# Layer-0 attention schedule: second-half score maxima moved into the first-half mixing steps, which switch to single-bank PSUM tiles

A Trainium2 kernel in raw Bass, reviewed for correctness before it was run.

## The reference

~~~python
import numpy as np
import jax
import jax.numpy as jnp
def _softmax(x, axis=-1):
    return jax.nn.softmax(x, axis=axis)
def _gelu(x):
    return jax.nn.gelu(x, approximate=True)
def _silu(x):
    return jax.nn.silu(x)
def _sigmoid(x):
    return jax.nn.sigmoid(x)
def _layernorm(x, axis=-1, eps=1e-05):
    m = jnp.mean(x, axis=axis, keepdims=True)
    v = jnp.var(x, axis=axis, keepdims=True)
    return (x - m) / jnp.sqrt(v + eps)
def _scatter_add(tgt, idx, src, axis=0):
    return tgt.at[idx].add(src)
def _segment_sum(src, seg, n):
    return jax.ops.segment_sum(src, seg, n)
kernel_name = 'mk_conv_attn_hybrid_d2_conv_nchw512_r2_d289b2'
def setup_inputs(seed: int=0):
    np.random.seed(seed)
    _w = jnp.asarray
    def _rec_inputs():
        import jax
        import jax.numpy as jnp
        _gk = jax.random.key(seed)
        x = -0.0002928 + 1 * jax.random.normal(jax.random.fold_in(_gk, 1), (8, 256, 32, 32), jnp.float32)
        return x
    x = _rec_inputs()
    def _L0_conv_setup():
        import jax, jax.numpy as jnp
        import numpy as np
        import math
        GROUPS = 32
        EPS = 1e-05
        N_HEADS = 8
        def group_norm(x, w, b):
            B, C, T = x.shape
            xg = x.reshape(B, GROUPS, C // GROUPS * T)
            mu = xg.mean(axis=-1, keepdims=True)
            var = xg.var(axis=-1, keepdims=True)
            xn = ((xg - mu) * jax.lax.rsqrt(var + EPS)).reshape(B, C, T)
            return xn * w[None, :, None] + b[None, :, None]
        key = jax.random.key(seed)
        ks = jax.random.split(key, 7)
        C = 256
        return {'x': jax.random.normal(ks[0], (8, C, 32, 32), dtype=jnp.float32), 'norm_w': jax.random.normal(ks[1], (C,), dtype=jnp.float32), 'norm_b': jax.random.normal(ks[2], (C,), dtype=jnp.float32), 'qkv_w': jax.random.normal(ks[3], (3 * C, C), dtype=jnp.float32) * 0.02, 'qkv_b': jax.random.normal(ks[4], (3 * C,), dtype=jnp.float32) * 0.02, 'proj_w': jax.random.normal(ks[5], (C, C), dtype=jnp.float32) * 0.02, 'proj_b': jax.random.normal(ks[6], (C,), dtype=jnp.float32) * 0.02}
    _L0_conv_all = _L0_conv_setup()
    _L0_conv_in = {k: v for k, v in _L0_conv_all.items() if k in ('norm_w', 'norm_b', 'qkv_w', 'qkv_b', 'proj_w', 'proj_b')}
    del _L0_conv_all
    def _L1_attn_setup():
        import math
        import jax, jax.numpy as jnp
        import numpy as np
        NUM_HEADS = 8
        key = jax.random.key(seed)
        ks = jax.random.split(key, 6)
        B, T, D = (2, 2048, 256)
        scale = 1.0 / math.sqrt(D)
        return {'combined_embed': jax.random.normal(ks[0], (B, T, D), dtype=jnp.float32), 'W_K': jax.random.normal(ks[1], (D, D), dtype=jnp.float32) * scale, 'b_K': jnp.zeros((D,), dtype=jnp.float32), 'W_Q': jax.random.normal(ks[2], (D, D), dtype=jnp.float32) * scale, 'b_Q': jnp.zeros((D,), dtype=jnp.float32), 'W_V': jax.random.normal(ks[3], (D, D), dtype=jnp.float32) * scale, 'b_V': jnp.zeros((D,), dtype=jnp.float32), 'W_O': jax.random.normal(ks[4], (D, D), dtype=jnp.float32) * scale, 'b_O': jnp.zeros((D,), dtype=jnp.float32)}
    _L1_attn_all = _L1_attn_setup()
    _L1_attn_in = {k: v for k, v in _L1_attn_all.items() if k in ('W_K', 'b_K', 'W_Q', 'b_Q', 'W_V', 'b_V', 'W_O', 'b_O')}
    del _L1_attn_all
    def _L1_ffn_setup():
        import jax, jax.numpy as jnp
        import numpy as np
        TOP_K = 2
        key = jax.random.key(seed)
        k1, k2, k3, k4 = jax.random.split(key, 4)
        B, S, d = (4, 1024, 256)
        E, H = (32, 64)
        x = jax.random.normal(k1, (B, S, d), dtype=jnp.float32)
        expert_sel = jax.random.normal(k2, (E, d), dtype=jnp.float32) / np.sqrt(d).astype(np.float32)
        keys = jax.random.normal(k3, (E, d, H), dtype=jnp.float32) / np.sqrt(d).astype(np.float32)
        values = jax.random.normal(k4, (E, H, d), dtype=jnp.float32) / np.sqrt(E * H).astype(np.float32)
        return {'x': x, 'expert_sel': expert_sel, 'keys': keys, 'values': values}
    _L1_ffn_all = _L1_ffn_setup()
    _L1_ffn_in = {k: v for k, v in _L1_ffn_all.items() if k in ('expert_sel', 'keys', 'values')}
    del _L1_ffn_all
    return {'x': x, 'L0_conv_norm_w': _L0_conv_in['norm_w'], 'L0_conv_norm_b': _L0_conv_in['norm_b'], 'L0_conv_qkv_w': _L0_conv_in['qkv_w'], 'L0_conv_qkv_b': _L0_conv_in['qkv_b'], 'L0_conv_proj_w': _L0_conv_in['proj_w'], 'L0_conv_proj_b': _L0_conv_in['proj_b'], 'L1_attn_W_K': _L1_attn_in['W_K'], 'L1_attn_b_K': _L1_attn_in['b_K'], 'L1_attn_W_Q': _L1_attn_in['W_Q'], 'L1_attn_b_Q': _L1_attn_in['b_Q'], 'L1_attn_W_V': _L1_attn_in['W_V'], 'L1_attn_b_V': _L1_attn_in['b_V'], 'L1_attn_W_O': _L1_attn_in['W_O'], 'L1_attn_b_O': _L1_attn_in['b_O'], 'L1_ffn_expert_sel': _L1_ffn_in['expert_sel'], 'L1_ffn_keys': _L1_ffn_in['keys'], 'L1_ffn_values': _L1_ffn_in['values']}
def reference(x, L0_conv_norm_w, L0_conv_norm_b, L0_conv_qkv_w, L0_conv_qkv_b, L0_conv_proj_w, L0_conv_proj_b, L1_attn_W_K, L1_attn_b_K, L1_attn_W_Q, L1_attn_b_Q, L1_attn_W_V, L1_attn_b_V, L1_attn_W_O, L1_attn_b_O, L1_ffn_expert_sel, L1_ffn_keys, L1_ffn_values):
    import jax
    import jax.numpy as jnp
    def _L0_conv_ref(x, norm_w, norm_b, qkv_w, qkv_b, proj_w, proj_b):
        import jax, jax.numpy as jnp
        import numpy as np
        import math
        GROUPS = 32
        EPS = 1e-05
        N_HEADS = 8
        def group_norm(x, w, b):
            B, C, T = x.shape
            xg = x.reshape(B, GROUPS, C // GROUPS * T)
            mu = xg.mean(axis=-1, keepdims=True)
            var = xg.var(axis=-1, keepdims=True)
            xn = ((xg - mu) * jax.lax.rsqrt(var + EPS)).reshape(B, C, T)
            return xn * w[None, :, None] + b[None, :, None]
        b, c, H, W = x.shape
        T = H * W
        xf = x.reshape(b, c, T)
        xn = group_norm(xf, norm_w, norm_b)
        qkv = jnp.einsum('oc,bct->bot', qkv_w, xn) + qkv_b[None, :, None]
        ch = c // N_HEADS
        qkv = qkv.reshape(b * N_HEADS, 3 * ch, T)
        q, k, v = (qkv[:, :ch], qkv[:, ch:2 * ch], qkv[:, 2 * ch:])
        scale = 1.0 / math.sqrt(math.sqrt(ch))
        weight = jnp.einsum('bct,bcs->bts', q * scale, k * scale)
        weight = jax.nn.softmax(weight.astype(jnp.float32), axis=-1).astype(qkv.dtype)
        a = jnp.einsum('bts,bcs->bct', weight, v).reshape(b, c, T)
        hout = jnp.einsum('oc,bct->bot', proj_w, a) + proj_b[None, :, None]
        return (xf + hout).reshape(b, c, H, W)
    def _L1_attn_ref(combined_embed, W_K, b_K, W_Q, b_Q, W_V, b_V, W_O, b_O):
        import math
        import jax, jax.numpy as jnp
        import numpy as np
        NUM_HEADS = 8
        B, T, D = combined_embed.shape
        H = NUM_HEADS
        hd = D // H
        K = combined_embed @ W_K + b_K
        Q = combined_embed @ W_Q + b_Q
        V = combined_embed @ W_V + b_V
        K = K.reshape(B, T, H, hd).transpose(0, 2, 1, 3)
        Q = Q.reshape(B, T, H, hd).transpose(0, 2, 1, 3)
        V = V.reshape(B, T, H, hd).transpose(0, 2, 1, 3)
        scores = jnp.einsum('bhqd,bhkd->bhqk', Q, K) / jnp.sqrt(jnp.float32(hd))
        causal = jnp.tril(jnp.ones((T, T), dtype=bool))
        scores = jnp.where(causal, scores, -jnp.inf)
        W = jax.nn.softmax(scores, axis=-1)
        Z = jnp.einsum('bhqk,bhkd->bhqd', W, V)
        Z = Z.transpose(0, 2, 1, 3).reshape(B, T, D)
        return Z @ W_O + b_O
    def _L1_ffn_ref(x, expert_sel, keys, values):
        import jax, jax.numpy as jnp
        import numpy as np
        TOP_K = 2
        B, S, d = x.shape
        E = keys.shape[0]
        xt = x.reshape(-1, d)
        T = xt.shape[0]
        sel = jax.nn.sigmoid(xt @ expert_sel.T)
        sel_val, sel_idx = jax.lax.top_k(sel, TOP_K)
        w = jnp.zeros((T, E), dtype=xt.dtype).at[jnp.arange(T)[:, None], sel_idx].add(sel_val)
        h = jax.nn.relu(jnp.einsum('td,edh->teh', xt, keys))
        out = jnp.einsum('teh,te,ehv->tv', h, w, values)
        return out.reshape(B, S, -1)
    def _gn(v, G=32, eps=1e-05):
        B_, C_, H_, W_ = v.shape
        g = v.reshape(B_, G, C_ // G, H_, W_)
        m = jnp.mean(g, axis=(2, 3, 4), keepdims=True)
        s = jnp.var(g, axis=(2, 3, 4), keepdims=True)
        return ((g - m) / jnp.sqrt(s + eps)).reshape(v.shape)
    def _ln_c(v, eps=1e-06):
        m = jnp.mean(v, axis=1, keepdims=True)
        s = jnp.var(v, axis=1, keepdims=True)
        return (v - m) / jnp.sqrt(s + eps)
    def _ln_t(v, eps=1e-05):
        m = jnp.mean(v, axis=-1, keepdims=True)
        s = jnp.var(v, axis=-1, keepdims=True)
        return (v - m) / jnp.sqrt(s + eps)
    def _to_tokens(v):
        B_, C_, H_, W_ = v.shape
        return v.reshape(B_, C_, H_ * W_).transpose(0, 2, 1)
    def _from_tokens(t, like):
        B_, C_, H_, W_ = like.shape
        return t.transpose(0, 2, 1).reshape(B_, C_, H_, W_)
    x = _L0_conv_ref(x, L0_conv_norm_w, L0_conv_norm_b, L0_conv_qkv_w, L0_conv_qkv_b, L0_conv_proj_w, L0_conv_proj_b)
    t = _to_tokens(x)
    t = t + _L1_attn_ref(_ln_t(t), L1_attn_W_K, L1_attn_b_K, L1_attn_W_Q, L1_attn_b_Q, L1_attn_W_V, L1_attn_b_V, L1_attn_W_O, L1_attn_b_O)
    t = t + _L1_ffn_ref(_ln_t(t), L1_ffn_expert_sel, L1_ffn_keys, L1_ffn_values)
    x = _from_tokens(t, x)
    return x
_drawn_inputs = setup_inputs
def setup_inputs(seed=0):
    import zlib
    import numpy as np
    out = dict(_drawn_inputs(seed))
    spreads = {'L1_attn_b_K': (0.0, 0.8),
     'L1_attn_b_Q': (0.0, 0.323),
     'L1_attn_b_V': (0.0, 0.1),
     'L1_attn_b_O': (0.0, 0.1)}
    factors = {'L0_conv_norm_w': 4.803, 'L0_conv_qkv_b': 3.424}
    for name, (base, spread) in spreads.items():
        noise = np.random.default_rng([zlib.crc32(name.encode()), seed]).standard_normal(out[name].shape)
        drawn = base * np.exp(spread * noise) if base else spread * noise
        out[name] = jnp.asarray(drawn.astype(out[name].dtype))
    for name, factor in factors.items():
        out[name] = (out[name] * factor).astype(out[name].dtype)
    return out
~~~

## The kernel before

This version passed the check below.

Parts that the change does not touch are left out, as marked.

~~~python
from contextlib import ExitStack
import numpy as np
import concourse.bass as bass
from concourse import mybir
ACT = mybir.ActivationFunctionType
ALU = mybir.AluOpType
AX_X = mybir.AxisListType.X
F32 = mybir.dt.float32
F32R = mybir.dt.float32r
BF16 = mybir.dt.bfloat16
P = 128
HALF = 512
HEADS_PER_GROUP = 4
MASKED = -1.0e30
def spread(main, side):
    out, done = [], 0
    for n, step in enumerate(main):
        out.append(step)
        upto = len(side) * (n + 1) // len(main)
        out += side[done:upto]
        done = upto
    return out
def rows_later(steps, by=2):
    out, held = [], []
    for s in steps:
        if s[0] == "row":
            held.append([s, by])
            continue
        out.append(s)
        for h in held:
            h[1] -= 1
        out += [h[0] for h in held if h[1] == 0]
        held = [h for h in held if h[1] > 0]
    return out + [h[0] for h in held]
class Steps:
    def __init__(self, tiles, halves, channel_tiles, expert_tiles):
        self.tiles, self.halves, self.groups, self.experts = tiles, halves, channel_tiles, expert_tiles
    def qk(self, st, g, halves=None):
        out = []
        for hf in range(self.halves) if halves is None else halves:
            out += [("qk", st, g, "q", hf), ("qk", st, g, "k", hf), ("stack", st, g, hf)]
        return out
    def v(self, st):
        return [("v", st, n) for n in range(self.tiles // 2)]
    def top(self, st, g, hf):
        per_half = self.tiles // self.halves
        out = []
        for j in range(HEADS_PER_GROUP):
            out += [("top", st, g, j, i) for i in range(per_half * hf, per_half * (hf + 1))] + [("row", st, g, j, hf)]
        return out
    def mix(self, st, g, hf, wide):
        last = self.tiles // self.halves * (hf + 1) if st else self.tiles
        return [("mix", st, g, hf, k, wide) for k in range(last)]
    def out(self, st, hf):
        return [("out", st, hf, ct) for ct in range(self.groups)]
    def first(self):
        return [("stats",), ("gn",), ("split", 0), ("split", 1)] + self.qk(0, 0) + self.v(0)[:2]
    def experts_of(self, tops):
        ups = [("up", hf, j) for hf in range(self.halves) for j in range(self.experts)]
        steps = spread(ups, tops) if tops else ups
        at = steps.index(("up", 0, self.experts - 1)) + 1
        behind = at + 2 if tops else at
        return steps[:at] + [("lower", 0)] + steps[at:behind] + [("down", 0)] + steps[behind:] + [("lower", 1)]
    def batch(self, experts):
        tops = rows_later(self.top(0, 0, 0) + self.top(0, 0, 1) + self.top(0, 1, 0) + self.top(0, 1, 1))
        if experts:
            steps = self.qk(0, 1, [0]) + [("logits",)] + self.v(0)[2:] + self.qk(0, 1, [1]) + [("inputs",)]
            steps += tops[:3] + [("turn",)] + tops[3:10] + self.experts_of(tops[10:])
        else:
            steps = self.v(0)[2:] + self.qk(0, 1) + tops
        a, b, c, d = (self.mix(0, g, hf, True) for hf in (0, 1) for g in (0, 1))
        steps += a[:1] + ([("down", 1)] if experts else []) + a[1:] + b[:1] + [("norm", 0, 0, 0), b[1], ("div", 0, 0, 0), b[2], ("fin", 0, 0, 0)] + b[3:]
        steps += c[:1] + [("norm", 0, 1, 0), c[1], ("div", 0, 1, 0), c[2], ("fin", 0, 1, 0), c[3]] + self.out(0, 0)
        steps += [c[4], ("lna", 0, 0), c[5], ("lnb", 0, 0), c[6], c[7], ("parts", 0)]
        steps += d[:1] + [("norm", 0, 0, 1), d[1]] + self.qk(1, 0, [0]) + [("div", 0, 0, 1), d[2], ("fin", 0, 0, 1)]
        t = rows_later(self.top(1, 0, 0))
        steps += d[3:5] + spread(d[5:8] + self.v(1)[:2], t)
        e, f, g, h = (self.mix(1, g, hf, hf == g) for hf in (0, 1) for g in (0, 1))
        t = rows_later(self.top(1, 1, 0))
        steps += e[:1] + [("norm", 0, 1, 1)] + self.qk(1, 1, [0]) + [("div", 0, 1, 1), e[1], e[2], ("fin", 0, 1, 1)]
        steps += [e[3]] + t[:3] + self.out(0, 1) + t[3:8] + [("lna", 0, 1)] + t[8:]
        steps += f[:1] + [("norm", 1, 0, 0), ("lnb", 0, 1), f[1], f[2], ("parts", 1), ("div", 1, 0, 0)]
        steps += self.qk(1, 0, [1]) + [("fin", 1, 0, 0)] + self.v(1)[2:]
        steps += spread([f[3]] + self.qk(1, 1, [1]), rows_later(self.top(1, 0, 1)))
        m = [g[1], ("div", 1, 1, 0), g[2], ("fin", 1, 1, 0)] + g[3:]
        t = rows_later(self.top(1, 1, 1))
        steps += g[:1] + [("norm", 1, 1, 0)] + spread(m[:-1], t[:-1]) + [m[-1], t[-1]]
        steps += h[:1] + [("norm", 1, 0, 1), h[1], ("div", 1, 0, 1), h[2], ("fin", 1, 0, 1), ("stats",), h[3]]
        steps += self.out(1, 0) + [("gn",), h[4], ("lna", 1, 0), h[5], ("split", 0), ("lnb", 1, 0), h[6], h[7]]
        steps += [("norm", 1, 1, 1), ("div", 1, 1, 1)] + self.qk(0, 0, [0]) + [("fin", 1, 1, 1)] + self.v(0)[:2]
        steps += self.out(1, 1)
        steps += [("split", 1), ("lna", 1, 1)] + self.qk(0, 0, [1]) + [("lnb", 1, 1)]
        return steps
    def last(self):
        return [("logits",), ("inputs",), ("turn",)] + self.experts_of([]) + [("down", 1)]
LINKS = {"stats": 3, "gn": 8, "div": 2, "lna": 1, "lnb": 5, "logits": 5}
N_CONSTS = 15
def events(steps):
    kinds = {}
    def add(kind, key):
        kinds.setdefault(kind, {})[key] = len(kinds.get(kind, {})) + 1
    turn = {"one": 0, "two": 0}
    def use(bank, key):
        add(f"{bank}{turn[bank] % 2}", key)
        turn[bank] += 1
    for s in steps:
        kind = s[0]
        add(kind, s)
        if kind in ("gn", "qk", "v", "out", "lna", "lnb", "logits", "turn", "up"):
            use("one", s)
        if kind == "mix":
            for n in range(2 if s[5] else HEADS_PER_GROUP):
                use("two" if s[5] else "one", s + (n,))
        if kind in ("top", "row"):
            use("two", s)
        if kind in ("norm", "down"):
            add("acc", s)
        if kind in ("split", "parts", "inputs"):
            add("acts", s)
        if kind == "stack":
            add(f"stacks{s[2]}{s[3]}", s[:3])
        for n in range(LINKS.get(kind, 0)):
            add("link", s + (n,))
    return kinds
def kernel_body(nc: bass.Bass, x, mats, vecs, norm_wb, sel_t, experts, out, w_dram):
    B, C, T = x.shape
    E = sel_t.shape[2]
    H = experts.shape[0] * P // E
    CT = C // P
    NH = T // HALF
    TT = T // P
    PH = HALF // P
    G = HEADS_PER_GROUP
    HD = P // G
    MID = 3 * HD
    ET = E * H // P
    EPT = P // H
    RING = 4
    SCALE = float(HD) ** -0.5
    NORM_GROUP = C // 32
    STACK = 16 * 3
    assert NH == 2 and ET * NH % RING == 0 and 4 * C == T
    plan = Steps(TT, NH, CT, ET)
    SECTIONS = {"first": plan.first(), "head": plan.batch(False), "body": plan.batch(True), "last": plan.last()}
    EVENTS = {name: events(steps) for name, steps in SECTIONS.items()}
    BEFORE = {"first": [], "head": ["first"], "body": ["first", "head"], "last": ["first", "head"]}
    class Section:
        def __init__(self, name, it=None):
            self.name, self.it = name, it
            self.steps, self.no = SECTIONS[name], EVENTS[name]
        def total(self, name, kind):
            return len(EVENTS[name].get(kind, {}))
        def value(self, kind, n, each=1):
            n += sum(self.total(b, kind) for b in BEFORE[self.name])
            if self.name == "body":
                return ((self.it - 1) * self.total("body", kind) + n) * each
            if self.name == "last":
                return ((B - 1) * self.total("body", kind) + n) * each
            return n * each
        def any(self, kind, n):
            value = n + sum(self.total(b, kind) for b in BEFORE[self.name])
            return value + ((B - 1) * self.total("body", kind) if self.name == "last" else 0) > 0
        def bank(self, u):
            return next((b, self.no[b][u]) for b in ("one0", "one1", "two0", "two1") if u in self.no.get(b, {}))
    def cols(st, i):
        return P * (i + 1) if st else T
    def first(st, hf, k):
        return max(0, P * (k - PH * hf)) if st else 0
    def last_tile(st, hf):
        return (PH * (hf + 1) if st else TT) - 1
    def last_mix(sec, s):
        _, st, g, hf = s
        return next(m for m in sec.no["mix"] if m[1:5] == (st, g, hf, last_tile(st, hf)))
    def half(hf):
        return slice(HALF * hf, HALF * hf + HALF)
    with ExitStack() as ctx:
        def sb(name, shape, dt=F32):
            return ctx.enter_context(nc.sbuf_tensor(name, shape, dt))
        def sem(name):
            return ctx.enter_context(nc.semaphore(name))
        w_hi = sb("w_hi", [P, 8, CT, C], F32R)
        w_lo = sb("w_lo", [P, 8, CT, C], F32R)
        bias = sb("bias", [P, 8, CT])
        gnw = sb("gnw", [P, 2, CT])
        sel_w = sb("sel_w", [P, CT, E])
        ident = sb("ident", [P, P])
        ident_bf = sb("ident_bf", [P, P], BF16)
        minus_bf = sb("minus_bf", [P, P], BF16)
        mask_qk = sb("mask_qk", [P, P], BF16)
        mask_kq = sb("mask_kq", [P, P], BF16)
        mean_w = sb("mean_w", [P, P])
        block_w = sb("block_w", [P, P])
        ones32 = sb("ones32", [P, HD])
        x_in = sb("x_in", [P, CT, T])
        x_res = sb("x_res", [P, CT, T])
        xt = sb("xt", [P, CT, HALF])
        xn = sb("xn", [P, CT, T])
        act_hi = sb("act_hi", [P, CT, T], F32R)
        act_lo = sb("act_lo", [P, CT, T], F32R)
        nat = sb("nat", [P, 4, T], F32R)
        stacks = sb("stacks", [P, 2, CT, G, T], F32R)
        q_st, k_st = stacks[:, 0, :, :, :], stacks[:, 1, :, :, :]
        v_sb = sb("v_sb", [P, TT, C])
        probs = sb("probs", [P, 2, G, HALF])
        squares = sb("squares", [P, CT, HALF])
        tops = sb("tops", [P, G, TT], BF16)
        rsum = sb("rsum", [P, HALF])
        o_sb = sb("o_sb", [P, HALF])
        var_sb = sb("var_sb", [P, HALF])
        rstd = sb("rstd", [P, HALF])
        st6 = sb("st6", [P, CT, NH, 6])
        mv = sb("mv", [P, CT, 2])
        small = sb("small", [P, 8, CT, 2])
        expert_sb = sb("expert_sb", [P, RING, CT * P + C])
        pad_sel = sb("pad_sel", [P, TT, E + 8])
        top8 = sb("top8", [P, TT, 8])
        w_turn = sb("w_turn", [P, NH, P])
        rtmp = squares[:, 0, :]
        w_tok = squares[:, 0, 0:TT * E].rearrange("p (i e) -> p i e", e=E)
        rest = squares[:, 1, 0:TT * (E + 8)].rearrange("p (i e) -> p i e", e=E + 8)
        gated = probs[:, 0, :, :]
        keys_parts = nat[:, 0, :].rearrange("p (r c) -> p r c", r=4)
        vals_parts = nat[:, 1, :].rearrange("p (r c) -> p r c", r=4)
        gated_hi = nat[:, 2, :].rearrange("p (r t) -> p r t", r=2)
        gated_lo = nat[:, 3, :].rearrange("p (r t) -> p r t", r=2)
        gate_bc = probs[:, 1, :, :]
        ps_two = ctx.enter_context(nc.psum_tensor("ps_two", [P, 2, T], F32))
        ps_one = ctx.enter_context(nc.psum_tensor("ps_one", [P, 2, HALF], F32))
        ps_acc = ctx.enter_context(nc.psum_tensor("ps_acc", [P, 2, HALF], F32))
        passed = sem("passed")
        passed_too = sem("passed_too")
        consts = sem("consts")
        fills = sem("fills")
        weights_in = sem("weights_in")
        weights_hi = sem("weights_hi")
        weights_lo = sem("weights_lo")
        x_loaded = sem("x_loaded")
        bank_full = {b: sem(f"{b}_full") for b in ("one0", "one1", "two0", "two1")}
        bank_read = {b: sem(f"{b}_read") for b in ("one0", "one1", "two0", "two1")}
        squared_read = sem("squared_read")
        offsets = sem("offsets")
        linked = sem("linked")
        gn_stats = sem("gn_stats")
        gn_var = sem("gn_var")
        gn_root = sem("gn_root")
        xt_ready = sem("xt_ready")
        logged = sem("logged")
        inverse = sem("inverse")
        ln_root = sem("ln_root")
        xn_ready = sem("xn_ready")
        acts_hi = sem("acts_hi")
        acts_lo = sem("acts_lo")
        nat_hi_ready = sem("nat_hi_ready")
        stacked = [[[sem(f"stacked{g}_{hf}_{j}") for j in range(G)] for hf in range(NH)] for g in range(CT)]
        v_ready = sem("v_ready")
        row_ready = sem("row_ready")
        mixed = sem("mixed")
        acc_read = sem("acc_read")
        out_read = sem("out_read")
        att_ready = sem("att_ready")
        att_hi = sem("att_hi")
        att_lo = sem("att_lo")
        squared = sem("squared")
        gates = sem("gates")
        gates_out = sem("gates_out")
        gate_in = [sem(f"gate_in{n}") for n in range(RING)]
        expert_in = [sem(f"expert_in{n}") for n in range(RING)]
        keys_up = sem("keys_up")
        keys_down = sem("keys_down")
        vals_up = sem("vals_up")
        vals_down = sem("vals_down")
        gated_up = sem("gated_up")
# ... lines 273 to 285 left out
        def _(sp):
# ... lines 287 to 292 left out
            def emit(sec, it):
# ... lines 294 to 299 left out
                for s in sec.steps:
                    if s[0] == "stack":
# ... lines 302 to 304 left out
                        if st:
                            hold(acc_read, "acc", sec.no["acc"][("norm", 0, g, NH - 1)])
                        elif g == 0 and sec.name != "first":
                            hold(acc_read, "acc", sec.no["acc"][("norm", 1, g, NH - 1)])
                        elif sec.name == "body":
                            hold(acc_read, "acc", 0)
# ... lines 311 to 320 left out
                    if s[0] == "turn":
                        read(s)
                        for i in range(TT):
                            sp.dma_start(w_dram[:, P * i:P * i + P],
                                         w_turn[E * (i % PH):E * (i % PH) + E, i // PH, :]).then_inc(gates_out, 16)
                    if s[0] == "down":
                        hf = s[1]
                        hold(acc_read, "acc", sec.no["acc"][s])
                        where = out[B - 1:B] if sec.name == "last" else out[bass.ds(it - 1, 1)]
                        sp.dma_start(where.rearrange("a (k p) t -> p (a k) t", p=P)[:, :, half(hf)],
                                     x_res[:, :, half(hf)]).then_inc(stored[hf], 16)
# ... lines 332 to 337 left out
        def _(pool):
# ... lines 339 to 362 left out
            def emit(sec, it):
# ... lines 364 to 366 left out
                def load_expert(m):
                    pool.dma_start(expert_sb[:, m % RING, :], experts[m % ET]).then_inc(expert_in[m % RING], 16)
                def load_gates(m):
                    hf, j = divmod(m, ET)
# ... lines 371 to 407 left out
        def _(pe):
# ... lines 409 to 419 left out
            def emit(sec, it):
                def bank(u):
                    b, n = sec.bank(u)
                    if sec.any(b, n - 1):
                        pe.wait_ge(bank_read[b], sec.value(b, n - 1))
                    return (ps_one if b[:3] == "one" else ps_two)[:, int(b[3]), :]
                def filled(mm, u):
                    mm.then_inc(bank_full[sec.bank(u)[0]], 1)
# ... lines 428 to 430 left out
                def maxima(s):
                    _, st, g, j, hf = s
                    u = ("top", st, g, j, PH * hf + PH - 1)
                    others = [("top", st, g, j, i) for i in range(PH * hf, PH * hf + PH - 1)]
                    others = [o for o in others if sec.bank(o)[0] != sec.bank(u)[0]]
                    return others[-1:] + [u]
                def times_values(s):
                    _, st, g, hf, k, wide = s
                    a = first(st, hf, k)
                    n = 2 if wide else G
                    read(s + (n - 2,))
                    read(s + (n - 1,))
                    if k == 0:
                        if g == 0:
                            pe.wait_ge(v_ready, sec.value("v", sec.no["v"][("v", st, (last_tile(st, hf) - 1) // 2)]))
                        if sec.any("acc", sec.no["acc"][("norm", st, g, hf)] - 1):
                            pe.wait_ge(acc_read, sec.value("acc", sec.no["acc"][("norm", st, g, hf)] - 1))
                        if sec.any("norm", sec.no["norm"][("norm", st, g, hf)] - 1):
                            pe.wait_ge(out_read, sec.value("norm", sec.no["norm"][("norm", st, g, hf)] - 1))
                    for j in range(G):
                        c = P * g + HD * j
                        pe.matmul(ps_acc[HD * j:HD * j + HD, 0, a:HALF], v_sb[:, k, c:c + HD],
                                  probs[:, sec.no["mix"][s] % 2, j, a:HALF],
                                  start=(k == 0), stop=(k == last_tile(st, hf)))
                def sums(s):
                    _, st, g, hf, k, _ = s
                    a = first(st, hf, k)
                    for j in range(G):
                        mm = pe.matmul(ps_acc[HD * j:HD * j + HD, 1, a:HALF], ones32[:],
                                       probs[:, sec.no["mix"][s] % 2, j, a:HALF],
                                       start=(k == 0), stop=(k == last_tile(st, hf)))
                    mm.then_inc(mixed, 1)
                def times_down(hf, j):
# ... lines 464 to 466 left out
                    if j == 0:
                        pe.wait_ge(acc_read, sec.value("acc", sec.no["acc"][("down", hf)] - 1))
                    for ct in range(CT):
                        mm = split(ps_acc[:, ct, :], expert(vals_parts, m, ct), (gated_hi[:, m % 2, :], gated_lo[:, m % 2, :]),
                                   j == 0, j == ET - 1)
                    mm.then_inc(downed, 1)
                for s in sec.steps:
                    kind = s[0]
                    if kind == "gn":
                        pe.wait_ge(gn_stats, sec.value("gn", sec.no["gn"][s]))
                        filled(pe.matmul(bank(s)[:, 0:2 * CT], block_w[:],
                                         small[:, 0, :, :].rearrange("p k s -> p (k s)"),
                                         start=True, stop=True), s)
                    elif kind == "qk":
                        _, st, g, w, hf = s
                        key = ("parts", hf) if st else ("split", hf)
                        if g == 0:
                            pe.wait_ge(acts_lo, sec.value("acts", sec.no["acts"][key]))
# ... lines 485 to 490 left out
                    elif kind == "v":
# ... lines 492 to 498 left out
                        filled(mm, s)
                    elif kind == "top":
                        _, st, g, j, i = s
                        if i % PH == 0:
                            for hf in [i // PH] if st else range(NH) if i == 0 else []:
                                n = sec.no[f"stacks{g}{hf}"][("stack", st, g)] if st or g else 0
                                pe.wait_ge(stacked[g][hf][j], sec.value(f"stacks{g}{hf}", n, STACK))
                        acc = bank(s)
                        n_keys = cols(st, i)
                        for c0 in range(0, n_keys, HALF):
                            c1 = min(c0 + HALF, n_keys)
                            diag = st == 1 and c1 == n_keys
                            mm = pe.matmul(acc[:, c0:c1], q_st[0:MID, g, j, P * i:P * i + P],
                                           k_st[0:MID, g, j, c0:c1], start=True, stop=not diag)
                            if diag:
                                mm = pe.matmul(acc[:, c1 - P:c1], ident_bf[:], mask_qk[:], start=False, stop=True)
                        filled(mm, s)
                    elif kind == "row":
# ... lines 517 to 521 left out
                        for i in range(PH * hf, PH * hf + PH):
                            mm = pe.matmul(acc[MID:MID + 1, P * i:P * i + P], tops[:, j, i:i + 1], minus_bf[:],
                                           start=True, stop=True)
                        filled(mm, s)
                    elif kind == "mix":
                        _, st, g, hf, k, wide = s
                        if k == 0:
                            pe.wait_ge(row_ready, sec.value("row", sec.no["row"][("row", st, g, G - 1, hf)]))
                        a = first(st, hf, k)
                        diag = st == 1 and k >= PH * hf
                        per = 2 if wide else 1
                        for n in range(G // per):
                            if n == G // per // 2 and k > 0:
                                times_values(("mix", st, g, hf, k - 1, wide))
                            u = s + (n,)
                            acc = bank(u)
                            for j in range(per * n, per * n + per):
                                at = acc[:, HALF * (j % per):HALF * (j % per) + HALF]
                                mm = pe.matmul(at[:, a:HALF], k_st[0:MID + 1, g, j, P * k:P * k + P],
                                               q_st[0:MID + 1, g, j, HALF * hf + a:HALF * hf + HALF],
                                               start=True, stop=not diag)
                                if diag:
                                    mm = pe.matmul(at[:, a:a + P], ident_bf[:], mask_kq[:], start=False, stop=True)
                            filled(mm, u)
                        if k > 0:
                            sums(("mix", st, g, hf, k - 1, wide))
                    elif kind == "norm":
                        _, st, g, hf = s
                        times_values(last_mix(sec, s))
                        sums(last_mix(sec, s))
                    elif kind == "out":
                        _, st, hf, ct = s
                        pe.wait_ge(att_lo, sec.value("fin", sec.no["fin"][("fin", st, CT - 1, hf)]))
                        acc = bank(s)
                        for k in range(CT):
# ... lines 557 to 589 left out
                    elif kind == "up":
# ... lines 591 to 599 left out
                        if j > 1:
                            times_down(hf, j - 2)
                    elif kind == "down":
                        times_down(s[1], ET - 2)
                        times_down(s[1], ET - 1)
# ... lines 605 to 610 left out
        def _(act):
# ... lines 612 to 616 left out
            def emit(sec, it):
                def full(u):
                    b, n = sec.bank(u)
                    act.wait_ge(bank_full[b], sec.value(b, n))
                    return (ps_one if b[:3] == "one" else ps_two)[:, int(b[3]), :]
                def read(u):
                    b, n = sec.bank(u)
# ... lines 624 to 626 left out
                def logarithms():
                    return sec.value("gn", gn_seen) + sec.value("lnb", lnb_seen) + sec.value("div", div_seen)
                def inverse_root(out_, var, ready):
                    act.activation(out_, var, ACT.Ln).then_inc(logged, 1)
# ... lines 631 to 637 left out
                for s in sec.steps:
# ... lines 639 to 649 left out
                    elif kind == "qk":
                        _, st, g, w, hf = s
                        acc = full(s)
                        if w == "q":
                            other = 1 - g
                            n = {(0, 0): 2, (0, 1): 0, (1, 0): 1, (1, 1): 1}[(st, g)] if sec.name != "first" else 0
                            for j in range(G):
                                if sec.any(f"stacks{other}{hf}", n):
# ... lines 658 to 667 left out
                    elif kind == "row":
# ... lines 669 to 674 left out
                        act.sem_inc(row_ready, 1)
                    elif kind == "mix":
                        _, st, g, hf, k, wide = s
                        a = first(st, hf, k)
                        n = sec.no["mix"][s]
                        if sec.any("mix", n - 2):
                            act.wait_ge(mixed, sec.value("mix", n - 2))
                        if n <= 2 and sec.name == "body":
                            act.wait_ge(acc_read, sec.value("acc", sec.no["acc"][("down", NH - 1)]))
                        per = 2 if wide else 1
                        for i in range(G // per):
                            acc = full(s + (i,)).rearrange("p (g t) -> p g t", g=per)
                            done(act.activation(probs[:, n % 2, per * i:per * i + per, a:HALF], acc[:, :, a:HALF],
                                                ACT.Exp, scale=SCALE), s + (i,))
                    elif kind == "norm":
                        _, st, g, hf = s
                        act.wait_ge(mixed, sec.value("mix", sec.no["mix"][last_mix(sec, s)]))
                        if sec.any("norm", sec.no["norm"][s] - 1):
                            act.wait_ge(att_ready, sec.value("div", sec.no["norm"][s] - 1))
                        act.copy(o_sb[:], ps_acc[:, 0, :]).then_inc(out_read, 1)
                    elif kind == "div":
                        _, st, g, hf = s
                        if sec.any("lnb", lnb_seen):
                            act.wait_ge(xn_ready, sec.value("lnb", lnb_seen))
                        div_seen += 1
                        act.wait_ge(acc_read, sec.value("acc", sec.no["acc"][("norm",) + s[1:]]))
                        act.activation(rstd[:], rsum[:], ACT.Ln).then_inc(logged, 1)
                        act.wait_ge(logged, logarithms())
                        act.activation(rstd[:], rstd[:], ACT.Exp, scale=-1.0).then_inc(inverse, 1)
                    elif kind == "fin":
                        _, st, g, hf = s
                        act.wait_ge(att_ready, sec.value("div", sec.no["norm"][("norm",) + s[1:]]))
                        act.activation(act_hi[:, g, half(hf)], rsum[:], ACT.Identity,
                                       bias=bias[:, 4 * st + 2, g:g + 1]).then_inc(att_hi, 1)
# ... lines 709 to 715 left out
                    elif kind == "lnb":
# ... lines 717 to 719 left out
                        if sec.any("lnb", lnb_seen - 1):
                            act.wait_ge(xn_ready, sec.value("lnb", lnb_seen - 1))
                        act.wait_ge(att_ready, sec.value("div", div_seen))
                        inverse_root(rstd[:], var_sb[:], ln_root)
                    elif kind == "parts":
# ... lines 725 to 727 left out
                    elif kind == "inputs":
                        read(("qk", 0, 1, "k", 1) if sec.name == "body" else ("logits",))
                        act.wait_ge(xn_ready, sec.value("lnb", 0))
                        act.copy(act_hi[:, :, :], xn[:, :, :]).then_inc(acts_hi, 1)
                    elif kind == "turn":
                        for g in range(CT):
                            for hf in range(NH):
                                for j in range(G):
                                    n = g if sec.name == "body" else 0
                                    act.wait_ge(stacked[g][hf][j], sec.value(f"stacks{g}{hf}", n, STACK))
                        for m in range(2):
# ... lines 739 to 754 left out
        def _(dve):
# ... lines 756 to 766 left out
            def emit(sec, it):
                def full(u):
                    b, n = sec.bank(u)
                    dve.wait_ge(bank_full[b], sec.value(b, n))
                    return (ps_one if b[:3] == "one" else ps_two)[:, int(b[3]), :]
                def read(u):
                    b, n = sec.bank(u)
# ... lines 774 to 789 left out
                for s in sec.steps:
# ... lines 791 to 838 left out
                    elif kind == "qk":
# ... lines 840 to 843 left out
                        done(dve.scalar_tensor_tensor(out=nat[:, n + 1, half(hf)], in0=acc, scalar=bias[:, m, g:g + 1],
                                                      in1=f(nat[:, n, half(hf)]), op0=ALU.add,
                                                      op1=ALU.subtract), s)
                    elif kind == "top":
                        _, st, g, j, i = s
                        acc = full(s)
                        if i % PH == 0:
                            if sec.any("row", sec.no["row"][("row", st, g, j, i // PH)] - G):
                                dve.wait_ge(row_ready, sec.value("row", sec.no["row"][("row", st, g, j, i // PH)] - G))
                        done(dve.reduce_max(tops[:, j, i:i + 1], acc[:, 0:cols(st, i)], AX_X), s)
                    elif kind == "norm":
                        _, st, g, hf = s
                        dve.wait_ge(mixed, sec.value("mix", sec.no["mix"][last_mix(sec, s)]))
                        if sec.any("fin", sec.no["norm"][s] - 1):
                            dve.wait_ge(att_lo, sec.value("fin", sec.no["norm"][s] - 1))
                        dve.tensor_copy(rsum[:], ps_acc[:, 1, :]).then_inc(acc_read, 1)
                    elif kind == "div":
                        _, st, g, hf = s
                        dve.wait_ge(inverse, sec.value("div", sec.no["div"][s]))
                        link(dve.tensor_tensor(rsum[:], rsum[:], rstd[:], ALU.mult))
                        link(dve.scalar_tensor_tensor(out=rsum[:], in0=rsum[:], scalar=-2.0, in1=rstd[:],
                                                      op0=ALU.add, op1=ALU.mult))
                        dve.wait_ge(out_read, sec.value("div", sec.no["div"][s]))
                        dve.scalar_tensor_tensor(out=rsum[:], in0=o_sb[:], scalar=-1.0, in1=rsum[:],
                                                 op0=ALU.mult, op1=ALU.mult).then_inc(att_ready, 1)
                    elif kind == "fin":
                        _, st, g, hf = s
                        n = sec.no["fin"][s]
                        dve.wait_ge(att_ready, sec.value("div", n))
                        dve.wait_ge(att_hi, sec.value("fin", n))
                        dve.scalar_tensor_tensor(out=act_lo[:, g, half(hf)], in0=rsum[:],
                                                 scalar=bias[:, 4 * st + 2, g:g + 1],
                                                 in1=f(act_hi[:, g, half(hf)]),
                                                 op0=ALU.add, op1=ALU.subtract).then_inc(att_lo, 1)
                    elif kind == "out":
                        _, st, hf, ct = s
                        acc = full(s)
                        before = x_res if st else x_in
                        if st == 0 and sec.name == "body":
                            dve.wait_ge(stored[hf], sec.value("turn", 1, 16))
# ... lines 884 to 940 left out
                    elif kind == "lower":
                        lower((s[1] + 1) * ET - 1)
                    elif kind == "down":
                        hf = s[1]
                        dve.wait_ge(downed, sec.value("up", (hf + 1) * ET))
# ... lines 946 to 950 left out
def next_batch(it, batches):
    return it + 1 if isinstance(it, int) else (it + 1) % batches
def kernel(**inputs):
    import concourse.bacc as bacc
# ... lines 955 to 957 left out
    T = Hh * Ww
    CT = C // P
# ... lines 960 to 968 left out
    E, _, H = keys.shape
    ET = E * H // P
# ... lines 971 to 984 left out
    args = [nc.dram_tensor(n, v.shape, mybir.dt.from_np(v.dtype), kind="ExternalInput").ap()
            for n, v in arrays.items()]
    out = nc.dram_tensor("out_dram", (B, C, T), F32, kind="ExternalOutput").ap()
    w_dram = nc.dram_tensor("gates_dram", (E, T), F32, kind="Internal").ap()
# ... lines 989 to 992 left out
~~~

## The change

The change takes the row maxima of the second query half of layer 0 out of the stretch before mixing. It interleaves them with the mixing of the first half, so that VectorE reductions overlap ScalarE exponentials. To leave the two-bank `ps_two` tiles free for the score tiles, the first-half mixes of both head groups run one head at a time through `ps_one`. The second-half mixes stay wide.

~~~diff
--- before.py
+++ after.py
@@ -61,16 +61,18 @@
         at = steps.index(("up", 0, self.experts - 1)) + 1
         behind = at + 2 if tops else at
         return steps[:at] + [("lower", 0)] + steps[at:behind] + [("down", 0)] + steps[behind:] + [("lower", 1)]
     def batch(self, experts):
-        tops = rows_later(self.top(0, 0, 0) + self.top(0, 0, 1) + self.top(0, 1, 0) + self.top(0, 1, 1))
+        tops = rows_later(self.top(0, 0, 0) + self.top(0, 1, 0))
         if experts:
             steps = self.qk(0, 1, [0]) + [("logits",)] + self.v(0)[2:] + self.qk(0, 1, [1]) + [("inputs",)]
             steps += tops[:3] + [("turn",)] + tops[3:10] + self.experts_of(tops[10:])
         else:
             steps = self.v(0)[2:] + self.qk(0, 1) + tops
-        a, b, c, d = (self.mix(0, g, hf, True) for hf in (0, 1) for g in (0, 1))
-        steps += a[:1] + ([("down", 1)] if experts else []) + a[1:] + b[:1] + [("norm", 0, 0, 0), b[1], ("div", 0, 0, 0), b[2], ("fin", 0, 0, 0)] + b[3:]
+        a, b, c, d = (self.mix(0, g, hf, hf == 1) for hf in (0, 1) for g in (0, 1))
+        steps += a[:1] + ([("down", 1)] if experts else []) + spread(a[1:], rows_later(self.top(0, 0, 1)))
+        m = [b[1], ("div", 0, 0, 0), b[2], ("fin", 0, 0, 0)] + b[3:]
+        steps += b[:1] + [("norm", 0, 0, 0)] + spread(m, rows_later(self.top(0, 1, 1)))
         steps += c[:1] + [("norm", 0, 1, 0), c[1], ("div", 0, 1, 0), c[2], ("fin", 0, 1, 0), c[3]] + self.out(0, 0)
         steps += [c[4], ("lna", 0, 0), c[5], ("lnb", 0, 0), c[6], c[7], ("parts", 0)]
         steps += d[:1] + [("norm", 0, 0, 1), d[1]] + self.qk(1, 0, [0]) + [("div", 0, 0, 1), d[2], ("fin", 0, 0, 1)]
         t = rows_later(self.top(1, 0, 0))
~~~

## The check

The check is the build for the chip, then a run in the instruction-level simulator with its race detector on. The run must end, and the outputs must be finite and agree with the reference within bounds. The ways it can end:

A. it passes
B. a data race: two accesses to the same memory (SBUF, PSUM or DRAM) that nothing orders, a PSUM bank conflict among them
C. a semaphore race: a wait that different increments can meet, or an increment or clear that is not ordered with a wait and can change what the wait sees
D. deadlock or hang: instructions wait on each other for ever, whether the build finds the cycle, the simulator stops, or the run times out
E. NaN or inf turns up in an output or on the way
F. wrong values: finite, but they differ from the reference by more than the check allows
G. a read of memory that was never written or still holds another tile's data, or an access out of bounds
H. the build refuses the kernel: no space, an operand or instruction that the hardware rules do not allow, or a check of the builder such as low-precision accumulation
I. the chip stops the program with an error

## The review, before the run

Every engine walks the same step list, and most counts are rebuilt from it. The risk is therefore in waits that relied on the old order or on the old number of bank uses.

**`tops` reuse: safe.** The tile is indexed by `j, i` and not by group. Row order is now (0,0,·,0), (0,1,·,0), (0,0,·,1), (0,1,·,1). VectorE's wait on row number minus `G` makes (0,1,j,0), number 5+j, wait for 1+j, which is its previous reader. (0,1,j,1), number 13+j, waits for 9+j. Both are exact.

**Row 96 of `q_st`: safe.** ScalarE fills half 1 while the PE reads half 0 of the same heads, so the columns are disjoint. Mixes `c` and `d` wait for rows 12 and 16, which are listed earlier.

**Stack arrival: safe.** Layer-0 tops wait for both halves at `i == 0`, and that step still runs first for each `g, j`. Restacking for layer 1 waits on `("norm", 0, g, NH - 1)`, which follows every moved top on the PE.

**`maxima`: safe.** Tops and rows still alternate over `two0` and `two1`.

**Narrow form: safe in itself.** `per = 1` gives `[P,1,512]`, and layer 1 already uses it. `times_values` reads uses 2 and 3, one on each bank.

**Expert interleave: probably safe.** `tops[10:]` shrinks from 70 entries to 30. One top now follows `("up",0,15)`, so `behind = at + 2` takes in `("up",1,0)` before `("down",0)`. The PE then issues up 16 before down 14, which is its usual distance of two. Some of the code for these steps is not shown.

**Head section:** ScalarE has no expert wait there, so the narrow `a` runs through.

**The place that deserves least trust is `a[:1] + ([("down", 1)] if experts else [])` in the body.** The first mix deliberately runs ahead of the last down step. `gated` and `gate_bc` alias `probs`, so ScalarE guards the first two mixes of a body trip:

`if n <= 2 and sec.name == "body": act.wait_ge(acc_read, ... ("down", NH - 1))`

`a[0]` is mix 1, so ScalarE reads none of its banks until VectorE has evacuated `("down", 1)`.

Before the change, `a[0]` was wide. It made two uses, one on `two0` and one on `two1`. The PE filled both without needing an exponential of `a[0]` and went on to `("down", 1)`.

Now `a[0]` makes four uses. The body's earlier uses of the one-bank tiles number 2 (qk) + 1 (logits) + 2 (v) + 2 (qk) + 1 (turn) + 32 (up) = 40. The four uses therefore land on `one0, one1, one0, one1`. Use 0 is `one0`'s 21st in the section and use 2 its 22nd.

Before use 2, `bank(u)` runs `pe.wait_ge(bank_read[b], sec.value(b, n - 1))`. That needs ScalarE's exponential of use 0.

In trip 1 ScalarE waits for `acc_read` ≥ 8 (head norms) + 2 = 10. Only 9 has arrived: the 8 norms and `("down", 0)`. VectorE's tenth increment waits for `downed` to count all 32 expert tiles of the trip. The last two come from `times_down(s[1], ET - 2)` and `times_down(s[1], ET - 1)` in the PE's `("down", 1)` step, which is behind the blocked `a[0]`.

The cycle is closed: PE waits for ScalarE, ScalarE for VectorE, and VectorE for the PE. No other instruction increments these semaphores to release it. The head completes, and the run stops in the first body trip. Moving `("down", 1)` ahead of `a[0]`, or keeping `a[0]` wide, would break the cycle.

No earlier race appeared in the head, and operand shapes are ones already in use.

Chances: A 3%, B 3%, C 1%, D 90%, E 0.5%, F 1%, G 0.5%, H 0.5%, I 0.5%.

Forecast: D

## The result

The version deadlocked.

~~~text
DeadlockException: Deadlock detected!
simulate(): machine quiescent with 9 timeline(s) still parked — deadlock:
  core 0 I-11188: parked on SemWait { wait: SyncWait { sync_type: semaphore, id: 171, ant_name: Some("downed"), wait_mode: sem_ge_reg, wait_value: None, wait_reg: Some("DVE_tmp_10826") }, receive_overhead_ns: 7 }
  core 0 I-11189: parked on DeviceAcquire { device: Engine { engine: DVE, component: WAIT_STAGE }, role: OTHER, parts: DeviceParts { mask: 65535, mode: 0 } }
  core 0 I-11191: parked on DeviceAcquire { device: Engine { engine: DVE, component: WAIT_STAGE }, role: OTHER, parts: DeviceParts { mask: 65535, mode: 0 } }
  core 0 I-315: parked on SemWait { wait: SyncWait { sync_type: semaphore, id: 149, ant_name: Some("acc_read"), wait_mode: sem_ge_reg, wait_value: None, wait_reg: Some("SP_tmp_312") }, receive_overhead_ns: 0 }
  core 0 I-4329: parked on DeviceAcquire { device: Engine { engine: PE, component: WAIT_STAGE }, role: OTHER, parts: DeviceParts { mask: 65535, mode: 0 } }
  core 0 I-4329: parked on SemWait { wait: SyncWait { sync_type: semaphore, id: 112, ant_name: Some("one0_read"), wait_mode: sem_ge_reg, wait_value: None, wait_reg: Some("PE_tmp_4326") }, receive_overhead_ns: 29 }
  core 0 I-4331: parked on DeviceAcquire { device: Engine { engine: PE, component: WAIT_STAGE }, role: OTHER, parts: DeviceParts { mask: 65535, mode: 0 } }
  core 0 I-534: parked on SemWait { wait: SyncWait { sync_type: semaphore, id: 149, ant_name: Some("acc_read"), wait_mode: sem_ge_reg, wait_value: None, wait_reg: Some("Pool_tmp_531") }, receive_overhead_ns: 8 }
  core 0 I-8471: parked on SemWait { wait: SyncWait { sync_type: semaphore, id: 149, ant_name: Some("acc_read"), wait_mode: sem_ge_reg, wait_value: None, wait_reg: Some("Activation_tmp_8467") }, receive_overhead_ns: 4 }
  Core 0: DVE waits for PE, PE waits for ACT, ACT waits for DVE.
  The program has branches, so an instruction said to be still to come may never run.
  Core 0: DVE is stuck at I-11188 (TensorTensor, kernel.py:948): downed (Sem171) is 30 and must be >= 32. PE I-3583 (Matmult, kernel.py:415) adds 1 on each pass of its loop, and PE is stuck in that loop at I-4329; 63 more instructions would add to it.
  Core 0: PE is stuck at I-4329 (Matmult, kernel.py:542): one0_read (Sem112) is 101 and must be >= 102. ACT I-8012 (Activation, kernel.py:753) adds 1 on each pass of its loop, and ACT is stuck in that loop at I-8471; 110 more instructions would add to it.
[cut]
~~~

## The repair

A later version passed the same check. Against the failing version:

~~~diff
--- before.py
+++ after.py
@@ -63,18 +63,19 @@
         return steps[:at] + [("lower", 0)] + steps[at:behind] + [("down", 0)] + steps[behind:] + [("lower", 1)]
     def batch(self, experts):
         tops = rows_later(self.top(0, 0, 0) + self.top(0, 1, 0))
         if experts:
             steps = self.qk(0, 1, [0]) + [("logits",)] + self.v(0)[2:] + self.qk(0, 1, [1]) + [("inputs",)]
             steps += tops[:3] + [("turn",)] + tops[3:10] + self.experts_of(tops[10:])
         else:
             steps = self.v(0)[2:] + self.qk(0, 1) + tops
         a, b, c, d = (self.mix(0, g, hf, hf == 1) for hf in (0, 1) for g in (0, 1))
+        a[:1] = self.mix(0, 0, 0, True)[:1]
         steps += a[:1] + ([("down", 1)] if experts else []) + spread(a[1:], rows_later(self.top(0, 0, 1)))
         m = [b[1], ("div", 0, 0, 0), b[2], ("fin", 0, 0, 0)] + b[3:]
         steps += b[:1] + [("norm", 0, 0, 0)] + spread(m, rows_later(self.top(0, 1, 1)))
         steps += c[:1] + [("norm", 0, 1, 0), c[1], ("div", 0, 1, 0), c[2], ("fin", 0, 1, 0), c[3]] + self.out(0, 0)
         steps += [c[4], ("lna", 0, 0), c[5], ("lnb", 0, 0), c[6], c[7], ("parts", 0)]
         steps += d[:1] + [("norm", 0, 0, 1), d[1]] + self.qk(1, 0, [0]) + [("div", 0, 0, 1), d[2], ("fin", 0, 0, 1)]
         t = rows_later(self.top(1, 0, 0))
         steps += d[3:5] + spread(d[5:8] + self.v(1)[:2], t)
         e, f, g, h = (self.mix(1, g, hf, hf == g) for hf in (0, 1) for g in (0, 1))
@@ -164,21 +165,23 @@
             return value + ((B - 1) * self.total("body", kind) if self.name == "last" else 0) > 0
         def bank(self, u):
             return next((b, self.no[b][u]) for b in ("one0", "one1", "two0", "two1") if u in self.no.get(b, {}))
     def cols(st, i):
         return P * (i + 1) if st else T
     def first(st, hf, k):
         return max(0, P * (k - PH * hf)) if st else 0
     def last_tile(st, hf):
         return (PH * (hf + 1) if st else TT) - 1
+    def mix_at(sec, st, g, hf, k):
+        return next(m for m in sec.no["mix"] if m[1:5] == (st, g, hf, k))
     def last_mix(sec, s):
         _, st, g, hf = s
-        return next(m for m in sec.no["mix"] if m[1:5] == (st, g, hf, last_tile(st, hf)))
+        return mix_at(sec, st, g, hf, last_tile(st, hf))
     def half(hf):
         return slice(HALF * hf, HALF * hf + HALF)
     with ExitStack() as ctx:
         def sb(name, shape, dt=F32):
             return ctx.enter_context(nc.sbuf_tensor(name, shape, dt))
         def sem(name):
             return ctx.enter_context(nc.semaphore(name))
         w_hi = sb("w_hi", [P, 8, CT, C], F32R)
         w_lo = sb("w_lo", [P, 8, CT, C], F32R)
@@ -528,31 +531,31 @@
                     elif kind == "mix":
                         _, st, g, hf, k, wide = s
                         if k == 0:
                             pe.wait_ge(row_ready, sec.value("row", sec.no["row"][("row", st, g, G - 1, hf)]))
                         a = first(st, hf, k)
                         diag = st == 1 and k >= PH * hf
                         per = 2 if wide else 1
                         for n in range(G // per):
                             if n == G // per // 2 and k > 0:
-                                times_values(("mix", st, g, hf, k - 1, wide))
+                                times_values(mix_at(sec, st, g, hf, k - 1))
                             u = s + (n,)
                             acc = bank(u)
                             for j in range(per * n, per * n + per):
                                 at = acc[:, HALF * (j % per):HALF * (j % per) + HALF]
                                 mm = pe.matmul(at[:, a:HALF], k_st[0:MID + 1, g, j, P * k:P * k + P],
                                                q_st[0:MID + 1, g, j, HALF * hf + a:HALF * hf + HALF],
                                                start=True, stop=not diag)
                                 if diag:
                                     mm = pe.matmul(at[:, a:a + P], ident_bf[:], mask_kq[:], start=False, stop=True)
                             filled(mm, u)
                         if k > 0:
-                            sums(("mix", st, g, hf, k - 1, wide))
+                            sums(mix_at(sec, st, g, hf, k - 1))
                     elif kind == "norm":
                         _, st, g, hf = s
                         times_values(last_mix(sec, s))
                         sums(last_mix(sec, s))
                     elif kind == "out":
                         _, st, hf, ct = s
                         pe.wait_ge(att_lo, sec.value("fin", sec.no["fin"][("fin", st, CT - 1, hf)]))
                         acc = bank(s)
                         for k in range(CT):
~~~

## Which parts matter

Each of these was run through the same check:

- only the part of the repair at lines 72 to 72 (from `steps += a[:1] + ([("down", 1)] if experts else []) + spread(a[1:], ro`) of the failing version: was refused by the build ("StopIteration:  /   line 538, in emit: times_values(("mix", st, g, hf, k - 1, wide)) /   line 444, in times_values: read(s + (n - 2,))")
- only the part of the repair at lines 173 to 175 (from `def last_mix(sec, s):`) of the failing version: deadlocked, as before
- the repair without its part at lines 72 to 72 (from `steps += a[:1] + ([("down", 1)] if experts else []) + spread(a[1:], ro`) of the failing version: deadlocked, as before
- the repair without its part at lines 537 to 537 (from `times_values(("mix", st, g, hf, k - 1, wide))`) of the failing version: was refused by the build ("StopIteration:  /   line 540, in emit: times_values(("mix", st, g, hf, k - 1, wide)) /   line 446, in times_values: read(s + (n - 2,))")

## Why

**The fault.** It comes from two lines of the change taken together. `a, b, c, d = (self.mix(0, g, hf, hf == 1) ...)` makes `a[0]` narrow. `steps += a[:1] + ([("down", 1)] if experts else []) + ...` still places that mix before `("down", 1)`.

**Code order of the steps involved.**
- PE: the four matmul groups of `a[0]`, then `("down", 1)`, which holds `times_down(s[1], ET - 2)` and `times_down(s[1], ET - 1)`.
- ScalarE: in `a[0]`, the wait on `acc_read` for `("down", NH - 1)`, then the exponentials that release the banks.
- VectorE: `("down", 0)`, `("lower", 1)`, then `("down", 1)`, which waits on `downed`. The printed lines show no VectorE step for `a[0]`.

**The bank counts.** A wide `a[0]` made one use of each `ps_two` tile, so the PE needed no exponential of `a[0]` before reaching `("down", 1)`. The narrow one makes four uses of the two `ps_one` tiles, so its third use needs the first to have been read.

The body makes 40 one-bank uses before `a[0]`: 2 qk, 1 logits, 2 v, 2 qk, 1 turn and 32 up. Uses 0 and 2 of `a[0]` are therefore `one0`'s 21st and 22nd in the section.

The "first" section makes 7 one-bank uses, 4 of them on `one0`. The head makes 153, of which 77 are on `one0`. In trip 1 the wait before use 2 is for 4 + 77 + 21 = 102. This is the tool's "one0_read (Sem112) is 101 and must be >= 102", at line 542, the mix matmul.

**The cycle.**
- PE waits at use 2 for ScalarE's exponential of use 0.
- ScalarE waits for `acc_read` ≥ 8 head norms + 2 = 10, in front of that exponential.
- VectorE would give the tenth increment in `("down", 1)`, but it waits there for `downed` ≥ 32. The count is 30: 16 for half 0 and 14 for half 1.
- The last two increments of `downed` lie in the PE's `("down", 1)`, behind the blocked mix.

The tool prints the same ring: "DVE waits for PE, PE waits for ACT, ACT waits for DVE." The parked waits of SP and Pool on `acc_read` fit as followers of the ring.

**The repair.** `a[:1] = self.mix(0, 0, 0, True)[:1]` makes `a[0]` wide again. Its two uses then fall on `two0` and `two1`, and the PE reaches `("down", 1)` without any exponential of `a[0]`. This removes the cycle itself; it does not silence the check. The repair without this line deadlocked as before.

The line does not work alone. `a[1]` is still narrow, and `times_values(("mix", st, g, hf, k - 1, wide))` rebuilds the previous step's tuple with the current step's `wide`. It then names a step that does not exist, and the build stopped with StopIteration. `mix_at` looks the step up without `wide`.

The run that left line 537 unrepaired was refused in the same way, so that edit is needed. The `mix_at` helper by itself left the deadlock in place. The `sums` edit was not isolated. By the code, its `sec.no["mix"][s]` would miss the same key (not run).

**Not settled.** Putting `("down", 1)` ahead of a narrow `a[0]` should also open the ring, but it was not run. The printed message does not give the value of `acc_read`; 9 is counted from the code.

## On a chip

The chip would hang too. The code makes three engines with in-order streams wait on each other's semaphores, and the Trainium skill's page "Debugging Trainium Hangs" lists an unsatisfiable set of semaphore waits as a cause of a kernel-level hang. The TensorE page says that only weight loads are pulled ahead and that matmuls stay in program order, so the PE could not reach the later down matmuls by reordering; no chip run is shown.

## The review in hindsight

The review was right in letter and cause. What decided it was counting that `a[0]` now makes four uses of the two one-bank tiles; the 40 earlier uses fix only that they land on `one0, one1, one0, one1`. It then set the PE's wait before use 2 against ScalarE's guard `if n <= 2 and sec.name == "body"`. The tool's 101 against 102 and 30 against 32 match that account in the first body trip.

Two statements need a qualification.

- "No other instruction increments these semaphores to release it" holds only for increments that can still be reached. Every `norm` step also adds to `acc_read`, and the tool counts 63 more instructions that would add to `downed` and 110 to `one0_read`. What holds is that the needed ones come behind the stuck steps.
- "keeping `a[0]` wide, would break the cycle" left out a consequence. `times_values(("mix", st, g, hf, k - 1, wide))` and the matching `sums` call assume that neighbouring mixes share `wide`. That one edit alone was refused by the build with StopIteration, and the printed lines would have shown why.

## What to carry to other kernels

When a step that runs ahead of another is moved to a different buffer pool, count how many buffer uses it now makes against the buffers there are. If it needs one buffer twice, its producer waits for its consumer inside the step. Check then whether that consumer is itself held for something that the producer only does later. When neighbouring steps are given different forms, look for code that rebuilds a neighbour's key from its own fields.
